# A change to a kernel

A Trainium2 kernel in raw Bass. Each change is traced through the code before it is run; then its result is given, and at the end why.

## The inputs

From the reference program:

~~~python
kernel_name = 'mk_cond_seq_d1_seqx_r4_7ba63e'
_drawn_inputs = setup_inputs
def setup_inputs(seed: int=0):
    np.random.seed(seed)
    _w = jnp.asarray
    def _rec_inputs():
        import jax
        import jax.numpy as jnp
        _rk = jax.random.key(seed)
        x = -0.0003482 + 1 * jax.random.normal(jax.random.fold_in(_rk, 1), (32, 256, 288), jnp.float32)
        _lenS = 256 - jax.random.randint(jax.random.fold_in(_rk, 7), (32,), 0, max(1, 256 // 4) + 1, jnp.int32)
        _lenS2 = 256 - jax.random.randint(jax.random.fold_in(_rk, 8), (32,), 0, max(1, 256 // 4) + 1, jnp.int32)
        cond_1152 = 0.00257642 + 1.0011 * jax.random.normal(jax.random.fold_in(_rk, 11), (32, 288), jnp.float32)
        return (x, cond_1152)
    x, cond_1152 = _rec_inputs()
    def _L0_cond_setup():
        import jax, jax.numpy as jnp
        import numpy as np
        from jax.scipy.linalg import expm
        N, D, COND_DIM = (288, 64, 288)
        B, T = (16, 256)
        def _rotation(cond, W, b):
            v = jax.nn.silu(cond) @ W.T + b
            iu, ju = jnp.triu_indices(D, k=1)
            A = jnp.zeros((cond.shape[0], D, D), dtype=v.dtype)
            A = A.at[:, iu, ju].set(v).at[:, ju, iu].set(-v)
            return expm(A)
        key = jax.random.key(seed)
        k1, k2, k3, k4, k5 = jax.random.split(key, 5)
        x = jax.random.normal(k1, (B, T, N), dtype=jnp.float32)
        cond = jax.random.normal(k2, (B, COND_DIM), dtype=jnp.float32)
        P = jax.random.normal(k3, (N, D), dtype=jnp.float32)
        n_skew = D * (D - 1) // 2
        bound = 1.0 / np.sqrt(COND_DIM)
        W = jax.random.uniform(k4, (n_skew, COND_DIM), minval=-bound, maxval=bound, dtype=jnp.float32)
        b = jax.random.uniform(k5, (n_skew,), minval=-bound, maxval=bound, dtype=jnp.float32)
        return {'x': x, 'cond': cond, 'P': P, 'W': W, 'b': b}
    _L0_cond_all = _L0_cond_setup()
    _L0_cond_in = {k: v for k, v in _L0_cond_all.items() if k in ('P', 'W', 'b')}
    del _L0_cond_all
    return {'x': x, 'cond_1152': cond_1152, 'L0_cond_P': _L0_cond_in['P'], 'L0_cond_W': _L0_cond_in['W'], 'L0_cond_b': _L0_cond_in['b']}
def setup_inputs(seed=0):
    import zlib
    import numpy as np
    out = dict(_drawn_inputs(seed))
    spreads = {}
    factors = {}
    for name, (base, spread) in spreads.items():
        noise = np.random.default_rng([zlib.crc32(name.encode()), seed]).standard_normal(out[name].shape)
        drawn = base * np.exp(spread * noise) if base else spread * noise
        out[name] = jnp.asarray(drawn.astype(out[name].dtype))
    for name, factor in factors.items():
        out[name] = (out[name] * factor).astype(out[name].dtype)
    return out
~~~

## The kernel

This version passes the check below. Parts that the changes do not touch are left out, as marked.

~~~python
from contextlib import ExitStack
import concourse.bass as bass
from concourse import mybir
F32 = mybir.dt.float32
F32R = mybir.dt.float32r
BF16 = mybir.dt.bfloat16
I32 = mybir.dt.int32
ALU = mybir.AluOpType
ACT = mybir.ActivationFunctionType
AX = mybir.AxisListType
NB = 32
T = 256
N = 288
D = 64
NC = 3
KC = N // NC
GB = 2
NG = NB // GB
BT = GB * T
NQ = NB // 2
PG = 4
NPG = NQ // PG
Q = 32
# ... lines 24 to 30 stand in the diff
NEWTON = 6
SWEEPS = 12
GENERAL_NEWTON = 24
NEWTON_TOL = 1e-4
SIGN_MARGIN = 256.0
C2, C3, C4, C5, C6 = 0.0416666571657677, 0.00138887393400706, 2.479333172713527e-05, 2.734932968796656e-07, 1.8413557053625046e-09
S1, S2, S3, S4, S5 = 0.166666591359001, 0.008333188068671657, 0.00019832099913381806, 2.7302947877662567e-06, 2.1809401449776777e-08
def rotation_kernel(nc, xb, cond, pc, pt, wd, bd, out):
    with ExitStack() as ctx:
        def sb(name, shape, dt=F32):
            return ctx.enter_context(nc.sbuf_tensor(name, shape, dt))
        def sem(name):
            return ctx.enter_context(nc.semaphore(name))
        x = sb("x", [KC, NG, NC, BT])
        def at_room(*tensors):
            with ExitStack() as room:
                return [room.enter_context(nc.sbuf_tensor(name, shape, dt)) for name, shape, dt in tensors]
        wq, xs = at_room(("wq", [KC + 1, NC, NV, BANK], F32), ("xs", [KC, 2, NC, 2, BT], F32R))
        pair = [128, NQ, 2, D]
# ... lines 50 to 55 stand in the diff
            ("fh", [128, NB, 2, D], F32R), ("em", [128, NQ, D], F32), ("tmp", [KC, 2, BT], F32),
            ("fl", [128, NB, 2, D], F32R), ("ys", [128, 2, 2, BT], F32R))
        room = sb("room", [128, 12288])
        y = sb("y", [128, NG, BT])
        pcs = sb("pcs", [KC, NC, D])
        phl = sb("phl", [KC, NC, 2, D], F32R)
        pts = sb("pts", [D, N])
        cnd = sb("cnd", [KC, NC, NB])
        cexp = sb("cexp", [KC, NC, NB])
        silu = sb("silu", [KC + 1, NC, NB])
        ident = sb("ident", [128, 128])
        neg3 = sb("neg3", [D, D])
        pos2 = sb("pos2", [D, D])
        phi = sb("phi", [D, D])
        su = sb("su", [D, D])
        suh = sb("suh", [D, D])
        colm = sb("colm", [D, 2 * D])
# ... lines 73 to 80 stand in the diff
        tm = sb("tm", [D, D])
        mm = sb("mm", [D, 2 * D])
        junk = sb("junk", [D, 2 * D])
        small = sb("small", [D, 8])
        qq = sb("qq", [D, 2 * D])
        qh = sb("qh", [D, 1])
# ... lines 87 to 97 left out
        inact = sb("inact", [D, D])
        sg = sb("sg", [128, 1])
        xd = sb("xd", [D, 2, D])
        bdx = sb("bdx", [128, 128])
        uuh = sb("uuh", [128, N], F32R)
        uul = sb("uul", [128, N], F32R)
# ... lines 104 to 110 stand in the diff
        bdb = sb("bdb", [128, NQ, 128])
        (vtri,) = at_room(("vtri", [128, 1024], F32))
        tri3, tri4 = (vtri[:, k * 512:(k + 1) * 512].rearrange("p (q j) -> p q j", q=NQ) for k in range(2))
        wst = sb("wst", [128, 2, BT], F32R)
        ps = [ctx.enter_context(nc.psum_tensor(f"ps{i}", [128, 512], F32)) for i in range(8)]
        pq = ps[0:2]
        py = ps[2:4]
        pe_ = ps[4:8]
        out_banks = (pe_[0], pq[0], pq[1]), (pe_[1], pe_[2], pe_[3])
        p_in, pt_in, c_in = sem("p_in"), sem("pt_in"), sem("c_in")
        w_in = [sem(f"w_in{i}") for i in range(4)]
        b_in = sem("b_in")
        x_in = [sem("x_in0"), sem("x_in1")]
        masks = sem("masks")
        idle_ones = sem("idle_ones")
        pool_chain = sem("pool_chain")
        ones_row = sem("ones_row")
        exp_done, silu_done = sem("exp_done"), sem("silu_done")
        dv = sem("dv")
        g_ps, gdiag, groot = sem("g_ps"), sem("gdiag"), sem("groot")
        qr_mm, qr_sb = sem("qr_mm"), sem("qr_sb")
        xs_used, y_sb = sem("xs_used"), sem("y_sb")
# ... lines 133 to 141 stand in the diff
        ex_act, ex_dve, ex_pool = sem("ex_act"), sem("ex_dve"), sem("ex_pool")
        gen_mm, gen_sb, gen_dv = sem("gen_mm"), sem("gen_sb"), sem("gen_dv")
        xtra_mm, xtra_sb = sem("xtra_mm"), sem("xtra_sb")
        final = sem("final")
        uu_mm, uu_sb = sem("uu_mm"), sem("uu_sb")
        em_sb, f_mm, f_hi, f_lo = sem("em_sb"), sem("f_mm"), sem("f_hi"), sem("f_lo")
        y_hi, y_lo_dve, y_lo_pool = sem("y_hi"), sem("y_lo_dve"), sem("y_lo_pool")
        w_mm, w_hi, w_lo = sem("w_mm"), sem("w_hi"), sem("w_lo")
        o_mm, o_dve, o_act, o_pool = sem("o_mm"), sem("o_dve"), sem("o_act"), sem("o_pool")
        stored = sem("stored")
        block = ctx.enter_context(nc.Block())
        @block.sync
        def _(sp):
# ... lines 155 to 159 left out
            sp.dma_start(wq[KC:KC + 1, 0, :, :], bd).then_inc(b_in, 16)
            for k in range(4):
# ... lines 162 to 165 left out
                sp.dma_start(wq[0:KC, :, k, :], wd[:, :, k, :]).then_inc(w_in[k], 16)
# ... lines 167 to 175 left out
            sp.wait_ge(stored, 16 * NG)
        @block.gpsimd
        def _(pool):
            n = [0]
            def link(ins):
                n[0] += 1
                ins.then_inc(pool_chain, 1)
                pool.wait_ge(pool_chain, n[0])
            link(nc.gpsimd.memset(mm[:, D:2 * D], 0.0))
            nc.gpsimd.memset(idle[:, :], 1.0).then_inc(idle_ones, 1)
# ... lines 186 to 206 stand in the diff
                                                 base=0, pattern=[[sign, Q]], channel_multiplier=-sign))
# ... lines 208 to 233 stand in the diff
                    pool.wait_ge(ex_dve, lv * NPG + (3 * NPG + g + 1))
                    nc.gpsimd.tensor_tensor(bdb[0:D, qs, 0:D], sc[0:D, qs, 1, :],
                                            onesm[0:D, 0:D].rearrange("p (a d) -> p a d", a=1).to_broadcast([D, PG, D]),
                                            ALU.mult).then_inc(ex_pool, 1)
            def y_low_odd(g):
                pool.wait_ge(y_hi, g + 1)
                nc.gpsimd.tensor_tensor(ys[:, 1, 1, :], y[:, g, :], ys[:, 1, 0, :].bitcast(F32), ALU.subtract).then_inc(y_lo_pool, 1)
            y_low_odd(1)
            for k in range(NG):
                if k % 2 == 0 and k + 3 < NG:
                    y_low_odd(k + 3)
                pool.wait_ge(o_act, k + 1)
                nc.gpsimd.tensor_tensor(x[:, k, 2, :], x[:, k, 2, :], tmp[:, k % 2, :], ALU.add).then_inc(o_pool, 1)
        def f_twice(k):
            return pe_[k][:, :].rearrange("p (b a d) -> p b a d", b=8, a=1).to_broadcast([128, 8, 2, D])
        @block.scalar
        def _(act):
            act.wait_ge(c_in, 16)
            nc.scalar.activation(cexp[:, :, :], cnd[:, :, :], ACT.Exp, scale=-1.0).then_inc(exp_done, 1)
            act.wait_ge(gdiag, 1)
            nc.scalar.activation(small[:, 1:2], small[:, 0:1], ACT.Sqrt).then_inc(groot, 1)
            act.wait_ge(p_in, 16)
            nc.scalar.activation(phl[:, :, 0, :], pcs[:, :, :], ACT.Copy).then_inc(p_hi, 1)
            for r in range(2):
# ... lines 258 to 264 stand in the diff
                        act.wait_ge(xs_used, h * 6 + (3 * r + c + 1))
                        nc.scalar.activation(xs[:, r, c, 0, :], x[:, bass.ds(h * 2 + (2 + r), 1), c, :].rearrange("p a t -> p (a t)"),
                                             ACT.Copy).then_inc(x_hi, 1)
                    nc.scalar.activation(y[:, bass.ds(h * 2 + r, 1), :].rearrange("p a t -> p (a t)"),
# ... lines 269 to 306 stand in the diff
                nc.scalar.activation(bdb[D:128, qs, D:128], sc[D:128, qs, 1, :], ACT.Copy).then_inc(ex_act, 1)
            with act.Fori(0, LEVELS) as lv:
                for g in range(NPG):
                    qs = slice(g * PG, (g + 1) * PG)
                    pg = pe_[g][:, :].rearrange("p (q k d) -> p q k d", q=PG, k=2)
                    act.wait_ge(ex_dve, lv * NPG + (4 * NPG + g + 1))
                    nc.scalar.activation(bdb[D:128, qs, D:128], sc[D:128, qs, 1, :], ACT.Copy)
                    nc.scalar.activation(sc[:, qs, 0, :], pg[:, :, 1, :], ACT.Copy, scale=4.0).then_inc(ex_act, 1)
            def y_high(g):
                if g >= 2:
                    act.wait_ge(w_mm, g - 1)
                nc.scalar.activation(ys[:, g % 2, 0, :], y[:, g, :], ACT.Copy).then_inc(y_hi, 1)
            act.wait_ge(em_sb, 2)
            y_high(0)
            def f_high(k):
                act.wait_ge(f_mm, k + 1)
                nc.scalar.activation(fh[:, k * 8:(k + 1) * 8, :, :], f_twice(k), ACT.Copy).then_inc(f_hi, 1)
# ... lines 324 to 359 left out
        def newton_pe(pe, mmsem, sbsem, k, filler=None):
            f = filler or (lambda: None)
            pe.wait_ge(sbsem, k)
            nc.tensor.matmul(pq[0][:, 0:D], gs[:, :], xx[:, 0:D], start=True, stop=True).then_inc(mmsem, 1)
            nc.tensor.matmul(pq[1][:, 0:D], ident[0:D, :], neg3[:, :], start=True, stop=False)
            f()
            pe.wait_ge(sbsem, k + 1)
            nc.tensor.matmul(pq[1][:, 0:D], xx[:, :], tm[:, :], start=False, stop=True).then_inc(mmsem, 1)
            f()
            pe.wait_ge(sbsem, k + 2)
            nc.tensor.matmul(pq[0][:, D:2 * D], mm[:, :], xx[:, D:2 * D], start=True, stop=True)
            nc.tensor.matmul(pq[0][0:D, 0:D], xx[:, D:2 * D], mm[:, 0:D], start=True, stop=True).then_inc(mmsem, 1)
            f()
# ... lines 373 to 387 left out
        def x_low(v, g, r):
            v.wait_ge(x_hi, g * 3 + 3)
            src = x[:, g, 2, :] if isinstance(g, int) else x[:, bass.ds(g, 1), 2, :].rearrange("p a t -> p (a t)")
            nc.vector.tensor_tensor(xs[:, r, 2, 1, :], src, xs[:, r, 2, 0, :].bitcast(F32), ALU.subtract).then_inc(x_lo_dve, 1)
        SWEEP_DV = 5
        def sweep_dve(v, mmsem, k, sbsem, dvsem, base, dst):
            v.wait_ge(mmsem, k)
            nc.vector.tensor_tensor_reduce(out=junk[:, 0:D], in0=pq[0][0:D, 0:D], in1=ident[0:D, 0:D],
                                           scale=-0.5, scalar=qh[:, 0:1], op0=ALU.mult, op1=ALU.add,
# ... lines 397 to 412 left out
        def general_dve(v):
            for h in range(2):
                last = nc.vector.tensor_scalar(xx[:, h * D:(h + 1) * D], ident[0:D, 0:D], small[:, 2:3], None, ALU.mult)
# ... lines 416 to 425 left out
            base = D * (GENERAL_NEWTON + 3)
# ... lines 427 to 437 left out
        def _(v):
            count = [0]
            def out_(ins):
                ins.then_inc(dv, 1)
                count[0] += 1
                return count[0]
            def start_x():
                for h in range(2):
                    last = nc.vector.tensor_scalar(xx[:, h * D:(h + 1) * D], ident[0:D, 0:D], small[:, 2:3], None, ALU.mult)
                return last
            v.wait_ge(masks, 1)
            v.wait_ge(g_ps, 1)
            nc.vector.tensor_tensor_reduce(out=junk[:, 0:D], in0=pq[0][0:D, 0:D], in1=ident[0:D, 0:D],
                                           scale=1.0, scalar=0.0, op0=ALU.mult, op1=ALU.add,
                                           accum_out=small[:, 0:1]).then_inc(gdiag, 1)
            for h in range(2):
                nc.vector.tensor_copy(gs[:, h * D:(h + 1) * D], pq[0][0:D, 0:D])
            v.wait_ge(groot, 1)
            v.wait_ge(dv, out_(nc.vector.reciprocal(small[:, 2:3], small[:, 1:2])))
            start_x().then_inc(qr_sb, 1)
            v.wait_ge(p_hi, 1)
            nc.vector.tensor_tensor(phl[:, :, 1, :], pcs[:, :, :], phl[:, :, 0, :].bitcast(F32), ALU.subtract).then_inc(p_lo, 1)
            v.wait_ge(exp_done, 1)
# ... lines 461 to 503 stand in the diff
                if NEWTON + i < NG:
                    x_low(v, NEWTON + i, i % 2)
                if i in behind:
                    behind[i]()
# ... lines 508 to 546 stand in the diff
                for h in range(2):
                    hs = slice(h * D, (h + 1) * D)
                    nc.vector.tensor_copy(bdz2[hs, qs, hs], zz[hs, qs, 0, :])
                for k, ratio in ((0, C6 / C5), (1, S5 / S4)):
# ... lines 551 to 558 stand in the diff
                qs = slice(g * PG, (g + 1) * PG)
                pg = pe_[g][:, :].rearrange("p (q k d) -> p q k d", q=PG, k=2)
# ... lines 561 to 574 stand in the diff
                v.wait_ge(ex_mm, 3 * NPG + g + 1)
                for k, factor in ((0, -2 * C3), (1, S2)):
# ... lines 577 to 582 stand in the diff
            v.wait_ge(dv, out_(nc.vector.tensor_scalar(st1[0:1, 4:5], st1[0:1, 3:4], 0.0, None, ALU.is_le)))
            v.wait_ge(dv, out_(nc.vector.scalar_tensor_tensor(out=st1[0:1, 5:6], in0=st1[0:1, 0:1], scalar=NEWTON_TOL,
                                                              in1=st1[0:1, 4:5], op0=ALU.is_le, op1=ALU.mult)))
            nc.vector.tensor_scalar(redo_qr[0:1, 0:1], st1[0:1, 5:6], -1.0, 1.0, ALU.mult, ALU.add).then_inc(flags, 1)
            v.wait_ge(flags, 1)
            v.wait_ge(more_sb, 1)
            deeper = v.value_load(more[0:1, 0:1], min_val=0, max_val=1)
            redo = v.value_load(redo_qr[0:1, 0:1], min_val=0, max_val=1)
            with v.If(redo):
                general_dve(v)
            for h in range(2):
                last = nc.vector.tensor_copy(xd[:, h, :], xx[:, 0:D])
            last.then_inc(final, 1)
            nc.vector.tensor_scalar(sg[0:D, :], uh[:, :], 0.0, -2.0, ALU.is_ge, ALU.mult).then_inc(final, 1)
            nc.vector.tensor_scalar(sg[D:128, :], uh[:, :], 0.0, -2.0, ALU.is_ge, ALU.mult).then_inc(final, 1)
            v.wait_ge(final, 3)
            nc.vector.tensor_scalar(sg[:, :], sg[:, :], 1.0, None, ALU.add).then_inc(final, 1)
            v.wait_ge(final, 4)
            for h in range(2):
# ... lines 602 to 619 stand in the diff
            with v.If(deeper):
                with v.Fori(0, EXTRA) as lv:
                    for g in range(NPG):
                        qs = slice(g * PG, (g + 1) * PG)
                        pg = pe_[g][:, :].rearrange("p (q k d) -> p q k d", q=PG, k=2)
                        v.wait_ge(xtra_mm, lv * NPG + (g + 1))
                        nc.vector.scalar_tensor_tensor(out=sc[:, qs, 1, :], in0=sc[:, qs, 1, :], scalar=2.0, in1=pg[:, :, 0, :],
                                                       op0=ALU.mult, op1=ALU.add).then_inc(xtra_sb, 1)
                        nc.vector.tensor_scalar(sc[:, qs, 0, :], pg[:, :, 1, :], 4.0, None, ALU.mult)
                        v.wait_ge(xtra_sb, lv * (2 * NPG) + (2 * g + 1))
                        for h in range(2):
                            hs = slice(h * D, (h + 1) * D)
                            last = nc.vector.tensor_copy(bdb[hs, qs, hs], sc[hs, qs, 1, :])
                        last.then_inc(xtra_sb, 1)
                v.wait_ge(xtra_sb, 2 * NPG * EXTRA)
            for k in range(2):
                qs = slice(k * 8, (k + 1) * 8)
                nc.vector.scalar_tensor_tensor(out=em[:, qs, :], in0=sc[:, qs, 0, :], scalar=-0.5, in1=sc[:, qs, 1, :],
                                               op0=ALU.mult, op1=ALU.add).then_inc(em_sb, 1)
# ... lines 639 to 665 left out
        def _(pe):
            def keep_clock(n, bank=pe_[3]):
                for _ in range(n):
                    nc.tensor.matmul(bank[:, :], idle[:, 0:128], idle[:, :], start=True, stop=True)
# ... lines 670 to 672 left out
            for c in range(NC):
                last = nc.tensor.matmul(pq[0][0:D, 0:D], pcs[:, c, :], pcs[:, c, :], start=(c == 0), stop=(c == NC - 1))
# ... lines 675 to 689 left out
            def block_fill(g, r):
                it = iter(range(NC))
                def fill():
                    y_chunk(g, r, next(it))
                    keep_clock(IDLE_N)
                return fill
            def v_product(m):
                n, c = m // NC, m % NC
                if c == 0:
                    pe.wait_ge(w_in[n], 16)
                kc = KC + 1 if c == 0 else KC
# ... lines 701 to 717 stand in the diff
            q1_pe(qr_mm)
            for j in range(SWEEPS):
                sweep_pe(pe, qr_mm, qr_sb, k + 1 + j)
# ... lines 721 to 738 stand in the diff
                for q in range(PG):
                    p = g * PG + q
# ... lines 741 to 748 stand in the diff
                for q in range(PG):
                    last = nc.tensor.matmul(pe_[g][:, q * D:(q + 1) * D], bdb[:, g * PG + q, :], zb[:, g * PG + q, 1, :],
                                            start=True, stop=True)
                last.then_inc(ex_mm, 1)
            pe.wait_ge(st_sb, 1)
            for j in range(3):
                last = nc.tensor.matmul(pq[1][0:1, j * D:(j + 1) * D], stats[:, j:j + 1], ident[0:D, 0:D], start=True, stop=True)
            last.then_inc(st_mm, 1)
# ... lines 757 to 762 stand in the diff
                pe.wait_ge(ex_dve, NPG + g + 1)
                products(g, bdz2, r1, ex_mm)
            keep_clock(IDLE_3, pq[0])
# ... lines 766 to 784 stand in the diff
                for g in range(NPG):
                    products(g, bdb, sc, xtra_mm)
                with pe.Fori(1, EXTRA) as lv:
                    for g in range(NPG):
                        pe.wait_ge(xtra_sb, lv * (2 * NPG) + (2 * g + 2 - 2 * NPG))
                        products(g, bdb, sc, xtra_mm)
            def f_products(k):
                h, q0 = k // 2, k % 2 * 8
                nc.tensor.matmul(pe_[k][:, :], bdx[h * D:(h + 1) * D, :],
# ... lines 794 to 801 left out
            for g in range(NG + 1):
                if g < NG:
# ... lines 804 to 810 left out
                    for r in range(GB):
                        b = g * GB + r
                        for k in range(2):
                            for f in (fh, fl):
                                last = nc.tensor.matmul(py[g % 2][:, r * T:(r + 1) * T],
# ... lines 816 to 819 left out
                if g >= 1:
                    k = g - 1
                    pe.wait_ge(w_lo, k + 1)
                    for c in range(NC):
# ... lines 824 to 830 left out
                        for j, uu in enumerate((uuh, uul)):
                            last = nc.tensor.matmul(bank[0:KC, :], uu[:, c * KC:(c + 1) * KC], wst[:, k % 2, :],
# ... lines 833 to 860 left out
~~~

## The check

Each version is built for the chip and then run in the instruction-level simulator with its race detector on. The run must end, and the outputs must be finite and agree with the reference within bounds. A version can fail by a data race, a semaphore race, a deadlock, NaN or inf, wrong values, a read of memory that it has not written, or a refusal by the build. The simulator fills memory that was never written with NaN and refuses most reads of bytes that still belong to an earlier tile.

## Change 1, to the kernel above

~~~diff
--- before.py
+++ after.py
@@ -24,7 +24,7 @@
 JH = Q // 2
 BANK = 512
 NV = 4
-IDLE_START, IDLE_G, IDLE_N0, IDLE_N, IDLE_S, IDLE_S2, IDLE_F, IDLE_B, IDLE_1, IDLE_2, IDLE_3, IDLE_4, IDLE_E = 6, 4, 3, 1, 0, 2, 3, 30, 4, 6, 6, 4, 8
+IDLE_START, IDLE_G, IDLE_N0, IDLE_N, IDLE_S2, IDLE_S3, IDLE_F, IDLE_B, IDLE_1, IDLE_2, IDLE_3, IDLE_4, IDLE_E = 6, 2, 3, 0, 2, 6, 3, 2, 4, 4, 4, 4, 6
 LEVELS = 3
 EXTRA = 10
 NORM_LIMIT = 21.0
@@ -50,6 +50,7 @@
         bdz, zb, zz, r1, sc, bdz2 = at_room(
             ("bdz", [128, NQ, 128], F32), ("zb", pair, F32), ("zz", pair, F32),
             ("r1", pair, F32), ("sc", pair, F32), ("bdz2", [128, NQ, 128], F32))
+        mid = bdz[:, :, :].rearrange("p q (k d) -> p q k d", k=2)
         flat = zz[:, :, :, :].rearrange("p q k d -> p (q k d)")
         v1, v2, tri1, tri2 = (flat[:, k:k + 512].rearrange("p (q j) -> p q j", q=NQ) for k in range(0, 2048, 512))
         fh, em, tmp, fl, ys = at_room(
@@ -73,8 +74,6 @@
         onesm = sb("onesm", [128, 128])
         upm = sb("upm", [128, Q])
         lom = sb("lom", [128, Q])
-        ups = sb("ups", [128, Q])
-        los = sb("los", [128, Q])
         idle = sb("idle", [128, BT], BF16)
         gs = sb("gs", [D, 2 * D])
         xx = sb("xx", [D, 2 * D])
@@ -104,7 +103,7 @@
         vsq = sb("vsq", [128, BANK])
         vss = sb("vss", [128, NB])
         cnt = sb("cnt", [128, 1])
-        nfac = sb("nfac", [128, 1])
+        nfac2 = sb("nfac2", [128, 1])
         fac = sb("fac", [128, 1])
         more = sb("more", [1, 1], I32)
         (vt,) = at_room(("vt", [Q, 2, NB, Q], F32))
@@ -133,9 +132,10 @@
         v_mm, b_sb = sem("v_mm"), sem("b_sb")
         vt_sb, vsq_done, vss_mm, v1_sb, v2_sb = sem("vt_sb"), sem("vsq_done"), sem("vss_mm"), sem("v1_sb"), sem("v2_sb")
         tri_pool = sem("tri_pool")
-        fac_sb = sem("fac_sb")
+        fac_sb, b_scaled = sem("fac_sb"), sem("b_scaled")
         p_hi, p_lo, x_hi, x_lo_pool, x_lo_dve = sem("p_hi"), sem("p_lo"), sem("x_hi"), sem("x_lo_pool"), sem("x_lo_dve")
-        bd0, bdz_clear = sem("bd0"), sem("bdz_clear")
+        bd0, bdz_clear, bdb_clear = sem("bd0"), sem("bdz_clear"), sem("bdb_clear")
+        low_act, low_sb = sem("low_act"), sem("low_sb")
         flags, more_sb = sem("flags"), sem("more_sb")
         st_mm, st_sb = sem("st_mm"), sem("st_sb")
         ex_mm = sem("ex_mm")
@@ -186,21 +186,24 @@
             link(nc.gpsimd.memset(ident[:, :], 0.0))
             nc.gpsimd.affine_select(out=ident[:, :], in_=ident[:, :], compare_op=ALU.not_equal, fill=1.0,
                                     base=0, pattern=[[-1, 128]], channel_multiplier=1).then_inc(masks, 1)
-            for dst, val in ((neg3, -3.0), (pos2, 2.0)):
+            def diagonal(dst, val):
                 link(nc.gpsimd.memset(dst[:, :], 0.0))
                 nc.gpsimd.affine_select(out=dst[:, :], in_=dst[:, :], compare_op=ALU.not_equal, fill=val,
                                         base=0, pattern=[[-1, D]], channel_multiplier=1).then_inc(masks, 1)
-            for dst, val in ((phi, -1.0), (su, 1.0), (suh, 0.5)):
+            def upper(dst, val):
                 link(nc.gpsimd.memset(dst[:, :], val))
-                last = nc.gpsimd.affine_select(out=dst[:, :], in_=dst[:, :], compare_op=ALU.is_gt, fill=0.0,
+                return nc.gpsimd.affine_select(out=dst[:, :], in_=dst[:, :], compare_op=ALU.is_gt, fill=0.0,
                                                base=0, pattern=[[1, D]], channel_multiplier=-1)
-                if dst is phi:
-                    link(last)
-                    last = nc.gpsimd.affine_select(out=dst[:, :], in_=dst[:, :], compare_op=ALU.not_equal, fill=-0.5,
-                                                   base=0, pattern=[[-1, D]], channel_multiplier=1)
-                last.then_inc(masks, 1)
+            diagonal(neg3, -3.0)
+            link(upper(phi, -1.0))
+            nc.gpsimd.affine_select(out=phi[:, :], in_=phi[:, :], compare_op=ALU.not_equal, fill=-0.5,
+                                    base=0, pattern=[[-1, D]], channel_multiplier=1).then_inc(masks, 1)
+            nc.gpsimd.memset(silu[KC:KC + 1, :, :], 1.0).then_inc(masks, 1)
+            diagonal(pos2, 2.0)
+            upper(su, 1.0).then_inc(masks, 1)
+            upper(suh, 0.5).then_inc(masks, 1)
             for dst, sign in ((upm, 1), (lom, -1)):
-                link(nc.gpsimd.memset(dst[:, :], 1.0))
+                link(nc.gpsimd.memset(dst[:, :], 2.0 ** -LEVELS))
                 for k in range(4):
                     rows = dst[k * Q:(k + 1) * Q, :]
                     link(nc.gpsimd.affine_select(out=rows, in_=rows, compare_op=ALU.is_gt, fill=0.0,
@@ -208,26 +211,26 @@
             link(nc.gpsimd.memset(colm[:, 0:D], 1.0))
             link(nc.gpsimd.memset(colm[:, D:2 * D], 0.0))
             link(nc.gpsimd.memset(onesm[:, :], 1.0))
-            nc.gpsimd.memset(silu[KC:KC + 1, :, :], 1.0).then_inc(masks, 1)
             with pool.Fori(0, NG // 2) as h:
                 for r in range(2):
                     for c in range(2):
                         pool.wait_ge(x_hi, h * 6 + (3 * r + c + 1))
                         nc.gpsimd.tensor_tensor(xs[:, r, c, 1, :], x[:, bass.ds(h * 2 + r, 1), c, :].rearrange("p a t -> p (a t)"),
                                                 xs[:, r, c, 0, :].bitcast(F32), ALU.subtract).then_inc(x_lo_pool, 1)
-            pool.wait_ge(v_mm, NV)
-            nc.gpsimd.memset(bdz[:, :, :], 0.0).then_inc(bdz_clear, 1)
             pool.wait_ge(v1_sb, 4)
+            nc.gpsimd.memset(bdb[:, :, :], 0.0).then_inc(bdb_clear, 1)
+            pool.wait_ge(v2_sb, 1)
+            for dst, src, mask in ((tri3, v2, upm), (tri4, v1, lom)):
+                nc.gpsimd.tensor_tensor(dst, src, mask[:, :].rearrange("p (a j) -> p a j", a=1).to_broadcast([128, NQ, Q]),
+                                        ALU.mult).then_inc(tri_pool, 1)
             v1_flat = v1[:, :, :].rearrange("p q j -> p (q j)")
             nc.gpsimd.tensor_tensor(vsq[:, :], v1_flat, v1_flat, ALU.mult).then_inc(vsq_done, 1)
-            nc.gpsimd.memset(bdb[:, :, :], 0.0).then_inc(bdz_clear, 1)
-            pool.wait_ge(fac_sb, 3)
-            pool.wait_ge(v2_sb, 1)
-            for dst, src, mask in ((tri3, v2, ups), (tri4, v1, los)):
-                nc.gpsimd.tensor_tensor(dst, src, mask[:, :].rearrange("p (a j) -> p a j", a=1).to_broadcast([128, NQ, Q]),
-                                        ALU.mult).then_inc(tri_pool, 1)
+            nc.gpsimd.memset(bdz[:, :, :], 0.0).then_inc(bdz_clear, 1)
             pool.wait_ge(xs_used, 3 * NG)
             nc.gpsimd.memset(bdz2[:, :, :], 0.0).then_inc(bdz_clear, 1)
+            for k, op in ((0, ALU.subtract), (1, ALU.add)):
+                pool.wait_ge(low_act, k + 1)
+                nc.gpsimd.tensor_tensor(sc[:, :, k, :], sc[:, :, k, :], zb[:, :, k, :], op).then_inc(low_sb, 1)
             with pool.Fori(0, LEVELS + 1) as lv:
                 for g in range(NPG):
                     qs = slice(g * PG, (g + 1) * PG)
@@ -258,7 +261,7 @@
                 act.wait_ge(x_in[r], 16)
                 for c in range(NC):
                     nc.scalar.activation(xs[:, r, c, 0, :], x[:, r, c, :], ACT.Copy).then_inc(x_hi, 1)
-            with act.Fori(0, NG // 2 - 1) as h:
+            def y_pair(h):
                 for r in range(2):
                     act.wait_ge(x_in[r], h * 16 + 32)
                     for c in range(NC):
@@ -269,38 +272,43 @@
                                          py[r][:, :], ACT.Copy).then_inc(y_sb, 1)
             def quadrants(r):
                 act.wait_ge(vt_sb, 2 * r + 2)
+                act.wait_ge(v_mm, NV)
                 for h in range(2):
                     k = (2 * h + r) * Q
                     nc.scalar.activation(v1[k:k + Q, :, :], vt[:, r, h * NQ:(h + 1) * NQ, :], ACT.Copy).then_inc(v1_sb, 1)
-            def y_out(g):
+            with act.Fori(0, 6) as h:
+                y_pair(h)
+            quadrants(0)
+            quadrants(1)
+            with act.Fori(6, NG // 2 - 1) as h:
+                y_pair(h)
+            for g in (NG - 2, NG - 1):
                 act.wait_ge(xs_used, 3 * g + 3)
                 nc.scalar.activation(y[:, g, :], py[g % 2][:, :], ACT.Copy).then_inc(y_sb, 1)
-            act.wait_ge(v_mm, NV)
-            quadrants(0)
-            y_out(NG - 2)
-            y_out(NG - 1)
-            quadrants(1)
-            act.wait_ge(fac_sb, 1)
-            act.wait_ge(v1_sb, 4)
             for h in range(2):
                 nc.scalar.activation(zb[h * D:h * D + Q, :, 1, Q:D], v1[h * D + Q:(h + 1) * D, :, :], ACT.Copy,
-                                     scale=fac[h * D + Q:(h + 1) * D, 0:1]).then_inc(b_sb, 1)
+                                     scale=2.0 ** -LEVELS).then_inc(b_sb, 1)
             act.wait_ge(v2_sb, 1)
             for h in range(2):
                 nc.scalar.activation(zb[h * D + Q:(h + 1) * D, :, 1, 0:Q], v2[h * D + Q:(h + 1) * D, :, :], ACT.Copy,
-                                     scale=nfac[h * D + Q:(h + 1) * D, 0:1]).then_inc(b_sb, 1)
+                                     scale=-2.0 ** -LEVELS).then_inc(b_sb, 1)
             act.wait_ge(b_sb, 8)
-            act.wait_ge(bdz_clear, 2)
+            act.wait_ge(bdb_clear, 1)
             nc.scalar.activation(bdb[D:128, :, D:128], zb[D:128, :, 1, :], ACT.Copy).then_inc(bd0, 1)
+            act.wait_ge(fac_sb, 1)
             for g in range(NPG):
                 qs = slice(g * PG, (g + 1) * PG)
                 act.wait_ge(ex_mm, g + 1)
                 nc.scalar.activation(zb[:, qs, 0, :], pe_[g][:, 0:PG * D].rearrange("p (q d) -> p q d", q=PG),
-                                     ACT.Copy, scale=-1.0).then_inc(ex_act, 1)
+                                     ACT.Copy, scale=nfac2[:, 0:1]).then_inc(ex_act, 1)
+                nc.scalar.activation(zb[:, qs, 1, :], zb[:, qs, 1, :], ACT.Copy, scale=fac[:, 0:1]).then_inc(b_scaled, 1)
             for g in range(NPG):
                 act.wait_ge(ex_mm, NPG + g + 1)
                 nc.scalar.activation(zz[:, g * PG:(g + 1) * PG, :, :].rearrange("p q k d -> p (q k d)"), pe_[g][:, :],
                                      ACT.Copy).then_inc(ex_act, 1)
+            act.wait_ge(ex_act, 2 * NPG)
+            for k, factor in ((0, -2 * C2), (1, S1)):
+                nc.scalar.activation(sc[:, :, k, :], zz[:, :, k, :], ACT.Copy, scale=factor).then_inc(low_act, 1)
             for g in range(NPG):
                 qs = slice(g * PG, (g + 1) * PG)
                 act.wait_ge(ex_dve, 3 * NPG + g + 1)
@@ -461,43 +469,47 @@
             v.wait_ge(dv, out_(nc.vector.tensor_scalar(cexp[:, :, :], cexp[:, :, :], 1.0, None, ALU.add)))
             v.wait_ge(dv, out_(nc.vector.reciprocal(cexp[:, :, :], cexp[:, :, :])))
             nc.vector.tensor_tensor(silu[0:KC, :, :], cnd[:, :, :], cexp[:, :, :], ALU.mult).then_inc(silu_done, 1)
-            v.wait_ge(masks, 7)
+            def v_out(n):
+                r, j0 = n // 2, n % 2 * JH
+                v.wait_ge(v_mm, n + 1)
+                nc.vector.transpose(vt[:, r, :, j0:j0 + JH].rearrange("p b j -> p j b"),
+                                    pe_[n][0:NB, :].rearrange("p (j i) -> p j i", j=JH)).then_inc(vt_sb, 1)
+            v.wait_ge(masks, 4)
             with v.Fori(0, NEWTON // 2 - 1) as i:
                 for r in range(2):
                     newton_dve(v, qr_mm, qr_sb, i * 6 + 3 * r)
                     x_low(v, i * 2 + r, r)
+            v.wait_ge(masks, 7)
             newton_dve(v, qr_mm, qr_sb, 3 * (NEWTON - 2))
             x_low(v, NEWTON - 2, 0)
             newton_dve(v, qr_mm, qr_sb, 3 * (NEWTON - 1), check=True)
             x_low(v, NEWTON - 1, 1)
+            v_out(0)
             v.wait_ge(gdiag, 2)
             nc.vector.tensor_reduce(stats[:, 0:1], junk[:, 0:D], AX.X, ALU.max, apply_absolute_value=True)
             k = 3 * NEWTON + 1
             q1_dve(v, qr_mm, k, qr_sb, dv, count[0])
             count[0] += 2
-            def v_out(n):
-                r, j0 = n // 2, n % 2 * JH
-                v.wait_ge(v_mm, n + 1)
-                nc.vector.transpose(vt[:, r, :, j0:j0 + JH].rearrange("p b j -> p j b"),
-                                    pe_[n][0:NB, :].rearrange("p (j i) -> p j i", j=JH)).then_inc(vt_sb, 1)
-            def v_mirror():
+            def mirror():
                 v.wait_ge(v1_sb, 4)
                 nc.vector.transpose(v2[:, :, :].rearrange("p q j -> p (q j)"), v1[:, :, :].rearrange("p q j -> p (q j)")).then_inc(v2_sb, 1)
-            def v_scale():
-                v.wait_ge(vss_mm, 1)
+            def triangles():
+                v.wait_ge(v2_sb, 1)
+                for dst, src, mask in ((tri1, v1, upm), (tri2, v2, lom)):
+                    out_(nc.vector.tensor_tensor(dst, src, mask[:, :].rearrange("p (a j) -> p a j", a=1).to_broadcast([128, NQ, Q]), ALU.mult))
+                tri_count.append(count[0])
+            def upper_blocks():
+                v.wait_ge(dv, tri_count[0])
                 for h in range(2):
-                    last = out_(nc.vector.tensor_reduce(vss[:, h * NQ:(h + 1) * NQ], pe_[1 + h][:, :].rearrange("p (q j) -> p q j", q=NQ),
-                                                        AX.X, ALU.add))
-                v.wait_ge(dv, last)
-                v.wait_ge(dv, out_(nc.vector.tensor_reduce(cnt[:, :], vss[:, :], AX.X, ALU.max)))
-                nc.vector.tensor_scalar(more[0:1, 0:1], cnt[0:1, :], NORM_LIMIT ** 2, None, ALU.is_gt).then_inc(more_sb, 1)
-                v.wait_ge(dv, out_(nc.vector.tensor_scalar(fac[:, :], cnt[:, :], NORM_LIMIT ** 2, (2.0 ** -EXTRA - 1.0) * 2.0 ** -LEVELS,
-                                                           ALU.is_gt, ALU.mult)))
-                v.wait_ge(dv, out_(nc.vector.tensor_scalar(fac[:, :], fac[:, :], 2.0 ** -LEVELS, None, ALU.add)))
-                nc.vector.tensor_scalar(nfac[:, :], fac[:, :], -1.0, None, ALU.mult).then_inc(fac_sb, 1)
-                nc.vector.tensor_scalar(ups[:, :], upm[:, :], fac[:, 0:1], None, ALU.mult).then_inc(fac_sb, 1)
-                nc.vector.tensor_scalar(los[:, :], lom[:, :], fac[:, 0:1], None, ALU.mult).then_inc(fac_sb, 1)
-            behind = {1: lambda: v_out(0), 3: lambda: v_out(1), 6: lambda: v_out(2), 9: lambda: v_out(3), 10: v_mirror, 11: v_scale}
+                    rows = slice(h * D, h * D + Q)
+                    nc.vector.tensor_tensor(zb[rows, :, 1, 0:Q], tri1[rows, :, :], tri2[rows, :, :], ALU.subtract).then_inc(b_sb, 1)
+            def lower_blocks():
+                v.wait_ge(tri_pool, 2)
+                for h in range(2):
+                    rows, other = slice(h * D, h * D + Q), slice(h * D + Q, (h + 1) * D)
+                    nc.vector.tensor_tensor(zb[other, :, 1, Q:D], tri3[rows, :, :], tri4[rows, :, :], ALU.subtract).then_inc(b_sb, 1)
+            tri_count = []
+            behind = {1: lambda: v_out(1), 4: lambda: v_out(2), 7: lambda: v_out(3), 8: mirror, 9: triangles, 10: upper_blocks}
             for i in range(SWEEPS):
                 sweep_dve(v, qr_mm, k + 1 + i, qr_sb, dv, count[0], ul)
                 count[0] += SWEEP_DV
@@ -508,39 +520,39 @@
             k += SWEEPS + 1
             sweep_dve(v, qr_mm, k, qr_sb, dv, count[0], ul2)
             count[0] += SWEEP_DV
-            v.wait_ge(fac_sb, 3)
-            v.wait_ge(v2_sb, 1)
-            for dst, src, mask in ((tri1, v1, ups), (tri2, v2, los)):
-                last = out_(nc.vector.tensor_tensor(dst, src,
-                                                    mask[:, :].rearrange("p (a j) -> p a j", a=1).to_broadcast([128, NQ, Q]), ALU.mult))
+            lower_blocks()
+            v.wait_ge(b_sb, 8)
+            v.wait_ge(bdb_clear, 1)
+            nc.vector.tensor_copy(bdb[0:D, :, 0:D], zb[0:D, :, 1, :]).then_inc(bd0, 1)
+            v.wait_ge(vss_mm, 1)
+            for h in range(2):
+                last = out_(nc.vector.tensor_reduce(vss[:, h * NQ:(h + 1) * NQ], py[h][:, :].rearrange("p (q j) -> p q j", q=NQ),
+                                                    AX.X, ALU.add))
             v.wait_ge(dv, last)
-            for h in range(2):
-                rows = slice(h * D, h * D + Q)
-                nc.vector.tensor_tensor(zb[rows, :, 1, 0:Q], tri1[rows, :, :], tri2[rows, :, :], ALU.subtract).then_inc(b_sb, 1)
-            v.wait_ge(tri_pool, 2)
-            for h in range(2):
-                rows, other = slice(h * D, h * D + Q), slice(h * D + Q, (h + 1) * D)
-                nc.vector.tensor_tensor(zb[other, :, 1, Q:D], tri3[rows, :, :], tri4[rows, :, :], ALU.subtract).then_inc(b_sb, 1)
-            v.wait_ge(b_sb, 8)
-            v.wait_ge(bdz_clear, 2)
-            nc.vector.tensor_copy(bdb[0:D, :, 0:D], zb[0:D, :, 1, :]).then_inc(bd0, 1)
+            v.wait_ge(dv, out_(nc.vector.tensor_reduce(cnt[:, :], vss[:, :], AX.X, ALU.max)))
+            nc.vector.tensor_scalar(more[0:1, 0:1], cnt[0:1, :], NORM_LIMIT ** 2, None, ALU.is_gt).then_inc(more_sb, 1)
+            v.wait_ge(dv, out_(nc.vector.tensor_scalar(fac[:, :], cnt[:, :], NORM_LIMIT ** 2, 2.0 ** -EXTRA - 1.0, ALU.is_gt, ALU.mult)))
+            v.wait_ge(dv, out_(nc.vector.tensor_scalar(fac[:, :], fac[:, :], 1.0, None, ALU.add)))
+            nc.vector.scalar_tensor_tensor(out=nfac2[:, :], in0=fac[:, :], scalar=-1.0, in1=fac[:, :], op0=ALU.mult, op1=ALU.mult).then_inc(fac_sb, 1)
             v.wait_ge(qr_sb, k + 1)
             v.wait_ge(dv, out_(nc.vector.tensor_tensor(junk[:, :], ul[:, :], ul2[:, :], ALU.subtract)))
             v.wait_ge(dv, out_(nc.vector.tensor_scalar(small[:, 4:5], hp[:, :], 2.0, 1.0, ALU.mult, ALU.add)))
             v.wait_ge(dv, out_(nc.vector.tensor_reduce(small[:, 5:6], junk[:, :], AX.X, ALU.max, apply_absolute_value=True)))
             v.wait_ge(dv, out_(nc.vector.tensor_scalar(stats[:, 1:2], small[:, 5:6], SIGN_MARGIN, None, ALU.mult)))
             nc.vector.tensor_reduce(stats[:, 2:3], small[:, 4:5], AX.X, ALU.max, apply_absolute_value=True, negate=True).then_inc(st_sb, 1)
-            def diag_from_psum(dst, g, scale):
+            def diag_from_psum(dst, g):
                 qs = slice(g * PG, (g + 1) * PG)
                 for h in range(2):
                     last = nc.vector.tensor_scalar(
                         dst[h * D:(h + 1) * D, qs, h * D:(h + 1) * D],
-                        pe_[g][h * D:(h + 1) * D, 0:PG * D].rearrange("p (q d) -> p q d", q=PG), scale, None, ALU.mult)
+                        pe_[g][h * D:(h + 1) * D, 0:PG * D].rearrange("p (q d) -> p q d", q=PG),
+                        nfac2[h * D:(h + 1) * D, 0:1], None, ALU.mult)
                 return last
-            v.wait_ge(bdz_clear, 3)
+            v.wait_ge(bdz_clear, 2)
+            v.wait_ge(fac_sb, 1)
             for g in range(NPG):
                 v.wait_ge(ex_act, g + 1)
-                diag_from_psum(bdz, g, -1.0).then_inc(ex_dve, 1)
+                diag_from_psum(bdz, g).then_inc(ex_dve, 1)
             for g in range(NPG):
                 qs = slice(g * PG, (g + 1) * PG)
                 v.wait_ge(ex_act, NPG + g + 1)
@@ -551,8 +563,9 @@
                     last = nc.vector.scalar_tensor_tensor(out=r1[:, qs, k, :], in0=zz[:, qs, k, :], scalar=ratio, in1=zb[:, qs, k, :],
                                                           op0=ALU.mult, op1=ALU.add)
                 last.then_inc(ex_dve, 1)
+            v.wait_ge(ex_mm, 2 * NPG)
             for k, ratio in ((0, C4 / C3), (1, S3 / S2)):
-                last = out_(nc.vector.scalar_tensor_tensor(out=sc[:, :, k, :], in0=zz[:, :, k, :], scalar=ratio, in1=zb[:, :, k, :],
+                last = out_(nc.vector.scalar_tensor_tensor(out=mid[:, :, k, :], in0=zz[:, :, k, :], scalar=ratio, in1=zb[:, :, k, :],
                                                            op0=ALU.mult, op1=ALU.add))
             v.wait_ge(dv, last)
             for g in range(NPG):
@@ -561,14 +574,9 @@
                 v.wait_ge(ex_mm, 2 * NPG + g + 1)
                 for k, factor in ((0, C5 / C3), (1, S4 / S2)):
                     last = nc.vector.scalar_tensor_tensor(out=r1[:, qs, k, :], in0=pg[:, :, k, :], scalar=factor,
-                                                          in1=sc[:, qs, k, :], op0=ALU.mult, op1=ALU.add)
+                                                          in1=mid[:, qs, k, :], op0=ALU.mult, op1=ALU.add)
                 last.then_inc(ex_dve, 1)
-            v.wait_ge(ex_dve, 3 * NPG)
-            out_(nc.vector.scalar_tensor_tensor(out=sc[:, :, 0, :], in0=zz[:, :, 0, :], scalar=-2 * C2, in1=zb[:, :, 0, :],
-                                                op0=ALU.mult, op1=ALU.subtract))
-            out_(nc.vector.scalar_tensor_tensor(out=sc[:, :, 1, :], in0=zz[:, :, 1, :], scalar=S1, in1=zb[:, :, 1, :],
-                                                op0=ALU.mult, op1=ALU.add))
-            v.wait_ge(dv, count[0])
+            v.wait_ge(low_sb, 2)
             for g in range(NPG):
                 qs = slice(g * PG, (g + 1) * PG)
                 pg = pe_[g][:, :].rearrange("p (q k d) -> p q k d", q=PG, k=2)
@@ -577,6 +585,14 @@
                     last = nc.vector.scalar_tensor_tensor(out=sc[:, qs, k, :], in0=pg[:, :, k, :], scalar=factor,
                                                           in1=sc[:, qs, k, :], op0=ALU.mult, op1=ALU.add)
                 last.then_inc(ex_dve, 1)
+            def double(lv):
+                for g in range(NPG):
+                    qs = slice(g * PG, (g + 1) * PG)
+                    pg = pe_[g][:, :].rearrange("p (q k d) -> p q k d", q=PG, k=2)
+                    v.wait_ge(ex_mm, lv * NPG + (4 * NPG + g + 1))
+                    nc.vector.scalar_tensor_tensor(out=sc[:, qs, 1, :], in0=sc[:, qs, 1, :], scalar=2.0, in1=pg[:, :, 0, :],
+                                                   op0=ALU.mult, op1=ALU.add).then_inc(ex_dve, 1)
+            double(0)
             v.wait_ge(st_mm, 1)
             v.wait_ge(dv, out_(nc.vector.tensor_reduce(st1[0:1, 0:3], pq[1][0:1, 0:3 * D].rearrange("p (k d) -> p k d", k=3), AX.X, ALU.max)))
             v.wait_ge(dv, out_(nc.vector.tensor_tensor(st1[0:1, 3:4], st1[0:1, 1:2], st1[0:1, 2:3], ALU.add)))
@@ -602,18 +618,13 @@
                 for k in range(2):
                     nc.vector.tensor_scalar(bdx[h * D:(h + 1) * D, k * D:(k + 1) * D], xx[:, D:2 * D], sg[0:D, 0:1], None,
                                             ALU.mult).then_inc(final, 1)
+            with v.Fori(1, LEVELS) as lv:
+                double(lv)
             v.wait_ge(uu_mm, 1)
             nc.vector.tensor_scalar(uuh[:, :], pq[1][:, 0:N], sg[:, 0:1], None, ALU.mult).then_inc(uu_sb, 1)
             v.wait_ge(uu_sb, 1)
             nc.vector.scalar_tensor_tensor(out=uul[:, :], in0=pq[1][:, 0:N], scalar=sg[:, 0:1], in1=uuh[:, :].bitcast(F32),
                                            op0=ALU.mult, op1=ALU.subtract).then_inc(uu_sb, 1)
-            with v.Fori(0, LEVELS) as lv:
-                for g in range(NPG):
-                    qs = slice(g * PG, (g + 1) * PG)
-                    pg = pe_[g][:, :].rearrange("p (q k d) -> p q k d", q=PG, k=2)
-                    v.wait_ge(ex_mm, lv * NPG + (4 * NPG + g + 1))
-                    nc.vector.scalar_tensor_tensor(out=sc[:, qs, 1, :], in0=sc[:, qs, 1, :], scalar=2.0, in1=pg[:, :, 0, :],
-                                                   op0=ALU.mult, op1=ALU.add).then_inc(ex_dve, 1)
             v.wait_ge(ex_act, (3 + LEVELS) * NPG)
             v.wait_ge(ex_pool, (1 + LEVELS) * NPG)
             v.wait_ge(ex_dve, (4 + LEVELS) * NPG)
@@ -701,17 +712,18 @@
                 ins = nc.tensor.matmul(pe_[n][0:NB, :], silu[0:kc, c, :], wq[0:kc, c, n, :], start=(c == 0), stop=(c == NC - 1))
                 if c == NC - 1:
                     ins.then_inc(v_mm, 1)
-            pe.wait_ge(masks, 7)
+            pe.wait_ge(masks, 4)
             keep_clock(IDLE_G)
             newton_pe(pe, qr_mm, qr_sb, 1, lambda: keep_clock(IDLE_N0))
             pe.wait_ge(p_lo, 1)
-            newton_pe(pe, qr_mm, qr_sb, 4, block_fill(0, 0))
-            newton_pe(pe, qr_mm, qr_sb, 7, block_fill(1, 1))
             pe.wait_ge(silu_done, 1)
             pe.wait_ge(b_in, 16)
+            for j in range(2):
+                newton_pe(pe, qr_mm, qr_sb, 4 + 3 * j, block_fill(j, j))
+                v_product(j)
             for j in range(3):
                 newton_pe(pe, qr_mm, qr_sb, 10 + 3 * j, block_fill(2 + j, j % 2))
-                v_product(j)
+                v_product(j + 2)
             pe.wait_ge(pt_in, 16)
             k = 3 * NEWTON + 1
             pe.wait_ge(qr_sb, k)
@@ -721,18 +733,19 @@
                 if j + NEWTON - 1 < NG:
                     for c in range(NC):
                         y_chunk(j + NEWTON - 1, (j + NEWTON - 1) % 2, c)
-                if j + 3 < NC * NV:
-                    v_product(j + 3)
-                elif j == SWEEPS - 1:
-                    pe.wait_ge(vsq_done, 1)
-                    for h in range(2):
-                        last = nc.tensor.matmul(pe_[1 + h][:, :], onesm[h * D:(h + 1) * D, :], vsq[h * D:(h + 1) * D, :], start=True, stop=True)
-                    last.then_inc(vss_mm, 1)
+                if j + NEWTON - 1 < NC * NV:
+                    v_product(j + NEWTON - 1)
                 else:
                     pe.wait_ge(vt_sb, 1)
-                    keep_clock(IDLE_S2, pe_[0])
+                    keep_clock(IDLE_S2 if j + NEWTON - 1 < NG else IDLE_S3, pe_[0])
             k += SWEEPS + 1
             sweep_pe(pe, qr_mm, qr_sb, k)
+            keep_clock(IDLE_S3, pe_[0])
+            pe.wait_ge(vsq_done, 1)
+            pe.wait_ge(y_sb, NG)
+            for h in range(2):
+                last = nc.tensor.matmul(py[h][:, :], onesm[h * D:(h + 1) * D, :], vsq[h * D:(h + 1) * D, :], start=True, stop=True)
+            last.then_inc(vss_mm, 1)
             def products(g, left, right, done, idle_after=0):
                 if idle_after:
                     keep_clock(idle_after)
@@ -741,8 +754,6 @@
                     last = nc.tensor.matmul(pe_[g][:, q * 2 * D:(q + 1) * 2 * D], left[:, p, :],
                                             right[:, p, :, :].rearrange("p k d -> p (k d)"), start=True, stop=True)
                 last.then_inc(done, 1)
-            pe.wait_ge(more_sb, 1)
-            deeper = pe.value_load(more[0:1, 0:1], min_val=0, max_val=1)
             keep_clock(IDLE_B, pe_[0])
             pe.wait_ge(bd0, 2)
             for g in range(NPG):
@@ -757,6 +768,7 @@
             keep_clock(IDLE_1, pq[0])
             for g in range(NPG):
                 pe.wait_ge(ex_dve, g + 1)
+                pe.wait_ge(b_scaled, g + 1)
                 products(g, bdz, zb, ex_mm)
             keep_clock(IDLE_2, pq[0])
             for g in range(NPG):
@@ -766,19 +778,25 @@
             for g in range(NPG):
                 pe.wait_ge(ex_dve, 2 * NPG + g + 1)
                 products(g, bdz2, r1, ex_mm)
+            keep_clock(IDLE_4, pq[0])
+            def double(lv):
+                for g in range(NPG):
+                    pe.wait_ge(ex_act, lv * NPG + (2 * NPG + g + 1))
+                    pe.wait_ge(ex_pool, lv * NPG + (g + 1))
+                    products(g, bdb, sc, ex_mm)
+            double(0)
+            double(1)
+            pe.wait_ge(more_sb, 1)
+            deeper = pe.value_load(more[0:1, 0:1], min_val=0, max_val=1)
             pe.wait_ge(flags, 1)
             redo = pe.value_load(redo_qr[0:1, 0:1], min_val=0, max_val=1)
             with pe.If(redo):
                 general_pe(pe)
+            for lv in range(2, LEVELS):
+                double(lv)
             pe.wait_ge(final, 1)
             nc.tensor.matmul(pq[1][:, 0:N], xd[:, :, :].rearrange("p k d -> p (k d)"), pts[:, :],
                              start=True, stop=True).then_inc(uu_mm, 1)
-            keep_clock(IDLE_4, pq[0])
-            with pe.Fori(0, LEVELS) as lv:
-                for g in range(NPG):
-                    pe.wait_ge(ex_act, lv * NPG + (2 * NPG + g + 1))
-                    pe.wait_ge(ex_pool, lv * NPG + (g + 1))
-                    products(g, bdb, sc, ex_mm)
             pe.wait_ge(ex_pool, NPG * (1 + LEVELS))
             pe.wait_ge(ex_act, (3 + LEVELS) * NPG)
             with pe.If(deeper):
~~~

### Trace

**Step 1. Hunks in order.**
- Idle constants: `IDLE_S` goes, `IDLE_S3` comes, several counts drop.
- `mid` is a view of `bdz`. `ups`, `los` go. `nfac` becomes `nfac2`.
- New semaphores: `b_scaled`, `bdb_clear`, `low_act`, `low_sb`.
- Pool: mask order, `upm`/`lom` filled with 2^-3, `bdb` clear moved, triangles before the norm, `sc` combined with `zb`.
- ACT: `quadrants` between two `y_pair` loops, constant scales, `nfac2`/`fac` scaling of `zb`, `sc` seeded from `zz`.
- DVE: `v_out` schedule, triangles inside the sweeps, norm moved late and read from `py`, `mid` for `sc`, `double(0)` early.
- PE: `v_product` earlier, norm matmul into `py`, `double(0)` and `double(1)` before `flags`.

**Step 2. Masks.** Increments run ident 1, neg3 2, phi 3, silu row 4, pos2 5, su 6, suh 7. PE waits for 4. `newton_pe` reads `ident`, `neg3`, and `v_product` reads the silu row; all are covered. Later masks reach PE through `qr_sb` from DVE, which waits for 7 before its last two Newton steps. The body of `newton_dve` is left out.

**Step 3. Who orders `upm` and `lom` for DVE, now that no `masks` count covers them?** Pool waits through `link` for them before its x loop, so each `x_lo_pool` follows them. `y_chunk` consumes that low half (its wait is in left-out lines), `xs_used` reaches ACT, ACT raises `v1_sb`, and `mirror` waits for 4. `triangles` runs one sweep later, so the chain closes.

**Step 4. Does ACT block the sweeps at `quadrants`?** `y_pair(0..5)` makes `x_hi` for groups 2 to 13 and y for 0 to 11. Its last waits need `xs_used` 36, group 11, which PE issues at j=6. `quadrants(1)` needs `vt_sb` 4, from `v_out(3)` at i=7. Before that DVE needs `x_low(13)`, `x_hi` 42, already made. `v_mm` 4 comes from `v_product(11)` at j=6. At i=8, `x_low(14)` needs `x_hi` 45; ACT is free by then, and `xs_used` 39 is group 12 at j=7. At i=9, `x_hi` 48 needs group 13, PE j=8, whose py bank was emptied with group 11. `Fori(6, 7)` makes one trip, then y for 14 and 15. No cycle.

**Step 5. `v_product` indices.** Newton calls give 0,1 then 2,3,4; sweeps j=0..6 give 5..11: all twelve once. `v_mm` 1, 2, 3, 4 fall at m=2, 5, 8, 11. DVE asks for them before the sweeps and at i=1, 4, 7, after PE j=0, 3, 6 respectively. `keep_clock` on `pe_[3]` inside the fills has count 0, and `pe_[0]` is reused for idling only after `vt_sb` 1.

**Step 6. Overlays.** In bytes per partition, wq (24576) lies under bdz, zb, zz; xs (24576) under r1, sc, bdz2. `v1` is in zz, and `quadrants` now waits `v_mm` NV first. Pool lost its own `v_mm` wait before clearing `bdz`, yet `v1_sb` 4 follows ACT's `v_mm` wait. `bdb`, allocated after the temporary `vt`, may share its bytes; its clear waits `v1_sb` 4, after the last read of `vt`. ACT writes `sc` after its `xs_used` 48 wait, and Pool and DVE reads of xs precede PE's use.

**Step 7. The removed `act.wait_ge(v1_sb, 4)`.** ACT reads `v1` rows that it wrote itself. Is completion established? ACT waits `xs_used` 48 for y 15. Group 15 consumes `x_low(15)`, issued by DVE at i=9, after `mirror` at i=8 had passed `v1_sb` 4. The ordering therefore returns to ACT through DVE and PE.

**Step 8. `b_sb` and `bd0`.** ACT gives 4, `upper_blocks` 2, `lower_blocks` 2: 8. Tri3 and tri4 wait `v2_sb`; `tri_pool` 2 gates the subtraction. Both `bd0` writers wait `bdb_clear` 1. `zz` overwrites v1, v2 and tri only after PE has seen `vsq_done` and `bd0`.

**Step 9. Norm.** PE waits `y_sb` NG, writes `py[0]`, `py[1]`, and raises `vss_mm`; DVE reduces those banks. Later users of py on PE come after `more_sb`, which follows the reduction. DVE waits for `vss_mm` after the final `sweep_dve`, PE issues it after the final `sweep_pe`; neither holds the other. `fac` is 1 or 2^-10 and `nfac2` is -fac².

**Step 10. Scaling.** zb0 = fac²·B², zb1 = fac·B, with B already 2^-3 V. The powers of two give the old values. In-place scaling of zb1 waits `ex_mm` g+1, when PE has finished that group, and `products(g, bdz, zb)` waits `b_scaled` g+1. Group g+1 still reads its own slice. DVE reads `pe_[g]` after `ex_act` g+1, so ACT and DVE do not meet in a bank; the second ACT instruction is in SBUF.

**Step 11. `mid`.** It overwrites `bdz` after `ex_mm` 2*NPG = 8: four for B², four for bdz products, so the last reader of `bdz` is done. `bdz_clear` 2 now covers bdz and bdz2.

**Step 12. `sc`.** ACT writes -2·C2·zz0 and S1·zz1 after `ex_act` 8; Pool subtracts zb0 and adds zb1, all SBUF and fp32; DVE waits `low_sb` 2. The formula is the old one. Pool's view of zb1 is covered: `b_scaled` reached PE, whose `ex_mm` ACT awaited before `low_act`.

**Step 13. Doublings.** PE `double(1)` needs `ex_act` 12+g+1 and `ex_pool` 4+g+1, both fed by `ex_dve` 16+g+1 from DVE `double(0)`, ahead of its flags work. PE then takes flags; DVE needs only the earlier `st_mm`. PE `double(2)` needs DVE `double(1)`, which precedes DVE's `uu_mm` wait; PE issues uu after `double(2)`. Totals stay 28, 24 and 16. pq[1] is overwritten only after `flags`.

**Step 14. Names.** `IDLE_S`, `nfac`, `ups`, `los` have no printed use left; left-out lines cannot be checked. Four semaphores are few against the 256 that the Trainium skill's quick reference gives per core, of which some are reserved.

**Step 15. Weighing.** No fault was found. The riskiest new access is ACT's read of `v1` without its own wait, closed by `act.wait_ge(xs_used, 3 * g + 3)` at g=15 through `x_low(15)` behind `mirror`. The forecast is that the version passes.

Verdict before the run: it passes the check (chance of passing: 86 in 100).

### Result

The version passed the check.

## Why change 1 passed

A near version failed with a data race:

~~~text
RaceCondition: Single-core race (core 0)
READ(zz) without proper synchronization with prior op WRITE(zz) which is Activation instruction #85, but this READ is only synchronized with Activation instructions through #84.
Prior Instruction I-508 : ACT Activation wait:S[ex_mm]>=5 out=[dt.float32@zz_set:[[2048, 128], [1, 512]]] in=[dt.float32@ps4_set:[[512, 128], [1, 512]], 0, 1, 0] func=ActivationFunctionType.Copy  update:S[ex_act]++1
Current Instruction I-515 : ACT Activation out=[dt.float32@sc_set:[[2048, 128], [128, 16], [1, 64]]] in=[dt.float32@zz_set:[[2048, 128], [128, 16], [1, 64]], 0, -0.0833333143315354, 0] func=ActivationFunctionType.Copy  update:S[low_act]++1
~~~

From that version to this one:

~~~diff
--- before.py
+++ after.py
@@ -307,4 +307,5 @@
                 nc.scalar.activation(zz[:, g * PG:(g + 1) * PG, :, :].rearrange("p q k d -> p (q k d)"), pe_[g][:, :],
                                      ACT.Copy).then_inc(ex_act, 1)
+            act.wait_ge(ex_act, 2 * NPG)
             for k, factor in ((0, -2 * C2), (1, S1)):
                 nc.scalar.activation(sc[:, :, k, :], zz[:, :, k, :], ACT.Copy, scale=factor).then_inc(low_act, 1)
~~~

The easiest place to break was the new pair of ACT instructions that seed `sc`. They read `zz`, which the four ACT copies just before them wrote. DVE did this work before, in instructions behind `v.wait_ge(ex_act, NPG + g + 1)`, so moving it to ACT turned a semaphore-ordered read into a same-engine read after write.

`act.wait_ge(ex_act, 2 * NPG)` keeps it right. `ex_act` rises by 4 in the `zb` loop and by 4 in the `zz` loop, so the value 8 means that all four `zz` copies have completed.

The near version differs only by lacking that line. Its message names the first `zz` copy, I-508 (`wait:S[ex_mm]>=5`, Activation #85), and the first seed, I-515, whose scale -0.0833333143315354 is `-2 * C2`. The seed was synchronized only through #84.

The rule comes from the message: ACT program order does not make an earlier ACT write visible. The Trainium skill's VectorE page supports it in part, with stale same-engine reads measured on DVE and for a ScalarE accumulator output used as the next op's `scale`. It reports no measurement for a plain ACT tile read. The near version's effect on a chip is not run.

The trace in hindsight. The forecast was right. Step 12 holds the deciding fact, "after `ex_act` 8", and 4 + 4 = 8 recounts. It records the wait without asking what an ACT read of ACT's own `zz` would lack without it, and step 15 names `v1` as the riskiest access instead. Step 7 asked that same-engine question for `v1`, and the pass agrees with its chain. Steps 3 and 7 rest on the waits of `y_chunk`, and step 2 on the body of `newton_dve`, all left out. The pass settles those doubts for the simulator only, along with the deadlock questions of steps 4 and 13.

To carry over. When work moves onto the engine that produced its input, and that engine is ACT or DVE, check that a semaphore wait or an explicit drain covers every producing instruction, because the old cross-engine wait disappears and program order does not replace it there. Count the increments up to the last producer.
